# A change to a kernel

A Trainium2 kernel in raw Bass. Each change is traced through the code before it is run; then its result is given, and at the end why.

## The inputs

The reference program's inputs, by name, type and shape:

~~~text
L0_attn_x: float32 [2, 1024, 128]
L0_attn_Wq: float32 [128, 128]
L0_attn_bq: float32 [128]
L0_attn_Wk: float32 [128, 128]
L0_attn_bk: float32 [128]
L0_attn_Wv: float32 [128, 128]
L0_attn_bv: float32 [128]
L0_attn_Wp: float32 [128, 128]
L0_attn_bp: float32 [128]
L0_attn_rel_bias_table: float32 [32, 16]
L0_ffn_Wr: float32 [128, 8]
L0_ffn_norm_w: float32 [8, 128]
L0_ffn_Wg: float32 [8, 128, 256]
L0_ffn_Wu: float32 [8, 128, 256]
L0_ffn_Wd: float32 [8, 256, 128]
L0_ffn_f_norm: float32 [128]
L0_ffn_fWg: float32 [128, 64]
L0_ffn_fWu: float32 [128, 64]
L0_ffn_fWd: float32 [64, 128]
~~~

## The kernel

This version passes the check below. Parts that the changes do not touch are left out, as marked.

~~~python
from contextlib import ExitStack
import concourse.bass as bass
from concourse import mybir
F32 = mybir.dt.float32
BF16 = mybir.dt.bfloat16
U32 = mybir.dt.uint32
I32 = mybir.dt.int32
ALU = mybir.AluOpType
ACT = mybir.ActivationFunctionType
AX = mybir.AxisListType
P = 128
B, T, C = 2, 1024, 128
H, D = 16, 8
TPB = T // P
TT = B * TPB
HG = 4
FLAT = 113
NG = B * H // HG
CH = 4
NCH = TT // CH
CW = CH * P
NB = 32
NV = 3 * P
# ... lines 24 to 26 left out
VW = D + 1
E_NUM, FF, F4, CAP = 8, 256, 64, 512
STACK_IN = 9 * 16
# ... lines 30 to 38 stand in the diff
SCALE = float(D) ** -0.5
LN_EPS, RMS_EPS = 1e-5, 1e-6
# ... lines 41 to 47 left out
AV_AT = [0, 3, 1, 0, 4, 4, 3, 2, 3, 4, 3, 2]
Y_AT = (7, 4)
M_AT = (6, 22)
M_LATE = 1
S_BEFORE = [
    [0, 0, 0, 0, 0, 0, 0, 0, 0, 0, 0, 0, 0, 2, 4, 5, 6, 7, 7, 10, 11, 12, 13],
    [16, 16, 16, 16, 16, 17, 18, 20, 22, 26, 27, 28, 28, 30, 34, 34, 36, 36, 38, 41, 43, 47, 50],
    [52, 56, 56, 58, 59, 63, 66, 68, 72, 72, 75, 76, 76, 79, 79, 82, 82, 84, 86, 89, 91, 95, 98],
    [100, 104, 104, 106, 107, 111, 114, 116, 120, 120, 123, 124, 124, 127, 127, 130, 130, 132, 134, 137, 139, 143, 146],
    [148, 152, 152, 154, 155, 159, 162, 164, 168, 168, 171, 172, 172, 175, 175, 178, 178, 180, 182, 185, 187, 191, 194],
    [196, 200, 200, 202, 203, 207, 210, 212, 214, 216, 216, 219, 220, 223, 223, 226, 226, 229, 231, 233, 235, 239, 242],
    [244, 247, 248, 248, 251, 255, 259, 260, 264, 267, 269, 271, 276, 276, 279, 280, 283, 284, 287, 289, 291, 294, 296],
# ... lines 60 to 68 left out
NEAR = [n for n, u in enumerate(UNITS) if near(*u)[0] < near(*u)[1]]
# ... lines 70 to 72 left out
SPANS = [(0, TPB), (TPB, TPB + CH), (TPB + CH, TT)]
SPAN_ENDS = {end // CH - 1: i for i, (_, end) in enumerate(SPANS)}
SPAN_STARTS = {first: i for i, (first, _) in enumerate(SPANS)}
LAST_NEAR = [2, 3, 5, 7, 9, 10, 11]
# ... lines 77 to 99 stand in the diff
    *[(58 + t // 2, 1 + 2 * (t % 2), ("U", t)) for t in range(TPB)], (59, 1, ("RI", 0)),
    (61, 3, ("C", 0)), (62, 3, ("C", 1)), (63, 3, ("D", 0)), (64, 1, ("MX", 0, 0)), (64, 3, ("MX", 0, 1)),
# ... lines 102 to 104 left out
    *[(unit, 3, ("DISP", j // 2, j % 2)) for j, unit in enumerate(DISPATCH_AT)],
# ... lines 106 to 154 left out
def attention_plan():
    out = list(PROLOGUE)
    scores = score_items()
# ... lines 158 to 162 left out
PLAN = attention_plan()
ST_NO = {item: i for i, item in enumerate(x for x in PLAN if x[0] in ("ST", "FLIP", "XT", "A", "C"))}
SLOT_NO = {item: i for i, item in enumerate(x for x in PLAN if x[0] in ("PROJ", "VP", "S", "M", "Y", "B", "D", "E"))}
# ... lines 166 to 171 left out
def layer_kernel(nc, x, Wq, bq, Wk, bk, Wv, bv, Wp, bp, table, Wr, norm_w, Wg, Wu, Wd, f_norm,
                 fWg, fWu, fWd, c_wide, c_onehot, c_mask, c_rows, c_ones, out):
    ctx = ExitStack()
    with ctx:
        def sb(name, shape, dt=F32):
            return ctx.enter_context(nc.sbuf_tensor(name, shape, dt))
        def sem(name):
            return ctx.enter_context(nc.semaphore(name))
# ... lines 180 to 185 left out
        ps_slot = ctx.enter_context(nc.psum_tensor("ps_slot", [P, 2, 1024], F32))
        ps_st = ctx.enter_context(nc.psum_tensor("ps_st", [P, 3, 512], F32))
        ps_av = ctx.enter_context(nc.psum_tensor("ps_av", [P, 512], F32))
        wide = sb("wide", [P, 2 * T + 5 * P + E_NUM + TT])
        cos_t, sin_t = wide[:, 0:T], wide[:, T:2 * T]
        ident = wide[:, 2 * T:2 * T + P]
# ... lines 192 to 198 left out
        onehot = y_flat[0:NB, 0:2 * NV]
        vmask = y_flat[0:H, 2 * NV:4 * NV].rearrange("p (v n) -> p v n", v=2)
        tab = sb("tab", [NB, H])
        flip_b = sb("flip_b", [P, P], BF16)
        below_b = sb("below_b", [P, P], BF16)
        ones_b = sb("ones_b", [P, P], BF16)
        x_sb = sb("x_sb", [P, TT, C])
        w_attn = sb("w_attn", [P, 8, C])
        bcol = sb("bcol", [P, 2])
        bcol_perm = sb("bcol_perm", [P, 4])
        xn_bias = sb("xn_bias", [P, TT])
        bv_row = sb("bv_row", [P, C])
        bp_row = sb("bp_row", [P, C])
# ... lines 212 to 215 left out
        q_stack = sb("q_stack", [P, NBUF, NM, HG, CW], BF16)
# ... lines 217 to 220 left out
        part_all = sb("part_all", [P, 2, 2, 3, CW], BF16)
        token_rows = sb("token_rows", [P, TT * ROW + 60 * TT])
        y_turned = sb("y_turned", [P, 2, CW])
        acts = sb("acts", [P, 2, CW])
        probs = sb("probs", [P, PBUF, HG, 512])
        neg_max = sb("neg_max", [P, NM, HG, MT])
        max_rows = sb("max_rows", [HG * MT, NM, MAX_PARTS, P], BF16)
# ... lines 228 to 238 stand in the diff
        uT = wide[:, 0:TT * P]
        u_rows = token_rows[:, 0:TT * ROW].rearrange("p (t c) -> p t c", c=ROW)
        small = token_rows[:, TT * ROW:TT * ROW + 57 * TT]
        yT = [y_turned[:, i, :] for i in range(2)]
        f_act = [acts[0:F4, i, :] for i in range(2)] + yT
        x1 = x_sb
# ... lines 245 to 272 left out
        x_in = [sem(f"x_in{i}") for i in range(NCH)]
        w_in = sem("w_in")
        c_in = sem("c_in")
        t_in = sem("t_in")
        rope_in = sem("rope_in")
        ones_in = sem("ones_in")
        late_in = sem("late_in")
        bp_in = sem("bp_in")
        const_b = sem("const_b")
        ones_done = sem("ones_done")
# ... lines 283 to 286 left out
        xn_done = [sem(f"xn_done{c}") for c in range(NCH)]
# ... lines 288 to 293 left out
        rope_done = sem("rope_done")
        part_hi = sem("part_hi")
# ... lines 296 to 301 stand in the diff
        bswap_sb = sem("bswap_sb")
# ... lines 303 to 306 left out
        vec_out = sem("vec_out")
        toep_in = sem("toep_in")
        xb_done = sem("xb_done")
        toep_rest = sem("toep_rest")
        factors_rest = sem("factors_rest")
        zero_in = [sem(f"zero_in{i}") for i in range(2)]
        half_in = [sem(f"half_in{i}") for i in range(NM)]
        stack_in = [sem(f"stack_in{i}") for i in range(NBUF)]
        slot_full = sem("slot_full")
        slot_used = sem("slot_used")
        scores = sem("scores")
# ... lines 318 to 382 left out
        def clear_rows(eng, first, n, done):
            for st, rows in ((q_stack, (M_ROW, CLEAR)), (q_stack, (CLEAR, P)), (k_stack, (CLEAR, P))):
                eng.dma_start(st[rows[0]:rows[1], first:first + n, :, :, :].rearrange("p a h b c -> p (a h b c)").bitcast(F32),
                              bass.AP(tensor=c_ones.tensor, offset=MAX_ROWS * NBUF * HG * T // 2,
                                      ap=[[0, rows[1] - rows[0]], [1, n * HG * T // 2]])).then_inc(done, 16)
        @block.sync
        def _(sp):
            for c in range(NCH):
# ... lines 391 to 396 stand in the diff
                    n, h = (c // 2) * 4 + j, c % 2
                    ap = bass.AP(tensor=(q_parts, k_parts)[i], offset=(n * NM + h) * 3 * HG * D * CW,
                                 ap=[[CW, HG * D], [HG * D * CW, 3], [1, CW]])
                    sp.dma_start(ap, part_f[i][c % 2][HG * D * j:HG * D * (j + 1), :, :]).then_inc(done, 16)
            def store_parts(c, groups, done):
                for i in range(2):
                    store_part(c, i, groups, done)
            sp.dma_start(bp_row[:, :], bass.AP(tensor=bp.tensor, offset=0, ap=[[0, P], [1, C]])).then_inc(bp_in, 16)
            def zero_max(buf, done):
                sp.dma_start(q_stack[M_ROW:M_ROW + 3, buf, :, :, :].rearrange("p h g t -> p (h g t)").bitcast(F32),
# ... lines 407 to 412 stand in the diff
            sp.wait_ge(vec_out, 32)
            load_tiles(sp, b_all, r_vec, 0, HG, toep_in)
            load_tiles(sp, f_all, g_vec, 0, HG, factors_in)
            def stack_rows(stack, buf, row, n, halves):
                return stack[row:row + n, buf, halves[0]:halves[-1] + 1, :, :].rearrange("p h g t -> p h (g t)")
            def part_rows(parts, n, part, count, halves):
                w = HG * CW
                return bass.AP(tensor=parts, offset=((n * NM + halves[0]) * 3 + part) * D * w,
# ... lines 421 to 433 left out
            def load_stack(n):
                buf = n % NBUF
                if n >= NBUF:
                    sp.wait_ge(exp_done, scores_of(n - NBUF, NU - 1))
                load_q(n, buf, (0, 1), stack_in[buf])
                load_k(n, buf, (0, 1), stack_in[buf])
                zero_max(buf, stack_in[buf])
            def put_max(n, h):
                for a in range(MAX_PARTS):
                    sp.wait_ge(mrows_sb[h], MAX_PARTS * n + a + 1)
                    dst = q_stack[M_ROW + a:M_ROW + a + 1, n % NBUF, h, :, :]
                    sp.dma_start(dst.rearrange("a g (t p) -> a (g t) p", p=P),
                                 max_rows[:, h, a, :]).then_inc(mrows_in[h], 16)
            for c in range(2):
                store_part(c, 0, (0,), first_out[0])
                store_part(c, 1, (0,), first_out[1])
                sp.wait_ge(first_out[0], 16 * (c + 1))
# ... lines 451 to 464 stand in the diff
                if n == 2:
                    store_parts(3, range(4), parts_out[3])
                put_max(n, 1)
                if n == 2:
                    for c in (2, 3):
                        sp.wait_ge(parts_out[c], PART_OUT)
                if n + 2 < NG:
                    load_stack(n + 2)
                if n == 1:
                    store_parts(2, range(4), parts_out[2])
                if n == 3:
                    for e in range(0, E_NUM, 2):
                        sp.dma_start(slots[e * CAP:(e + 2) * CAP, :], c_rows[:, :]).then_inc(init_out, 16)
                    for e in range(B * T // CAP):
                        sp.dma_start(parts[2 * e * CAP:2 * (e + 1) * CAP, :], c_rows[:, 0:C]).then_inc(zero_out, 16)
            sp.wait_ge(exp_done, scores_of(NG - 2, NU - 1))
            for dst, src in ((wg_all, Wg), (wu_all, Wu)):
                sp.dma_start(dst, src.rearrange("e h f -> h e f")).then_inc(ew_in, 16)
            sp.dma_start(wd_all, Wd.rearrange("e (c p) h -> p (e c) h", p=P)).then_inc(ew_in, 16)
            def load_slots(e, i):
                src = slots[bass.ds(e * CAP, CAP), :].rearrange("(p j) c -> p j c", j=4)
                sp.dma_start(slot_in[i], src).then_inc(es_in[i], 16)
            sp.wait_ge(dispatched, 2 * TT * 16)
            load_slots(0, 0)
            load_slots(1, 1)
            def more_slots(e, i):
                sp.wait_ge(ewt_done, 2 * (e - 1))
                sp.sem_inc(slots_free, 1)
# ... lines 493 to 496 left out
            for i in range(2):
                sp.wait_ge(scattered[i], 64 * E_NUM // 2)
            pairs = parts[0:2 * B * T, :].rearrange("(t p k) c -> p t k c", p=P, k=2)
            for c in range(NCH):
                r = slice(c * CH, (c + 1) * CH)
                sp.dma_start(both[:, r, :, :], pairs[:, r, :, :]).then_inc(both_in[c], 16)
            for c in range(NCH):
                r = slice(c * CH, (c + 1) * CH)
                sp.wait_ge(sum_done, c + 1)
                sp.dma_start(out_tiles[:, r, :], x1[:, r, :]).then_inc(out_done, 16)
            sp.wait_ge(out_done, 16 * NCH)
# ... lines 508 to 513 stand in the diff
            pool.dma_start(fn_col[:, :], f_norm.rearrange("(p a) -> p a", a=1)).then_inc(late_in, 16)
            pool.dma_start(e_norm[:, :], norm_w.rearrange("e h -> h e"), allow_slow_non_contiguous=True).then_inc(late_in, 16)
            pool.dma_start(fw[:, 0:F4], fWg[:, :]).then_inc(fw_in, 16)
            pool.dma_start(fw[:, F4:2 * F4], fWu[:, :]).then_inc(fw_in, 16)
            pool.dma_start(fw[0:F4, 2 * F4:2 * F4 + C], fWd[:, :]).then_inc(fw_in, 16)
# ... lines 519 to 541 stand in the diff
                lo, hi, fo = near(qb, kt)
                pr = probs[:, u % PBUF, :, lo:hi]
                pool.wait_ge(exp_done, scores_of(n, u))
                if fo == 0:
                    diag = probs[:, u % PBUF, :, lo:lo + P]
# ... lines 547 to 577 left out
            for what in PLAN:
# ... lines 579 to 587 left out
                elif kind == "ADD":
                    add_halves(*what[1:])
                elif kind == "REST":
                    take_first(*what[1:])
# ... lines 592 to 598 stand in the diff
                        near_product(n, u)
# ... lines 600 to 603 left out
            pool.wait_ge(zero_out, 16 * (B * T // CAP))
            def scatter_rows(e, i):
                pool.wait_ge(eo_done, 6 * (e + 1))
                for j in range(4):
                    pool.indirect_dma_start(parts[:, :], bass.IndirectOffsetOnAxis(ap=e_tok[:, i, j:j + 1], axis=0),
                                            e_out[i][:, j, :], None, bounds_check=2 * (B * T + 2 * CAP) - 1,
# ... lines 610 to 612 left out
            for i in range(2):
                pool.wait_ge(scattered[i], 64 * E_NUM // 2)
# ... lines 615 to 628 stand in the diff
                plain = w_attn[:, 4 + i, :].rearrange("p (n d g) -> p n d g", g=HG, d=D)
                other = w_attn[:, 6 + i, :].rearrange("p (n d g) -> p n d g", g=HG, d=D)
                act.activation(plain, src, ACT.Copy).then_inc(swapped, 1)
                for a in range(2):
                    d0, d1 = a * D // 2, (1 - a) * D // 2
                    act.activation(other[:, :, d0:d0 + D // 2, :], src[:, :, d1:d1 + D // 2, :], ACT.Copy).then_inc(swapped, 1)
            act.wait_ge(c_in, 48)
            act.activation(flip_b[:, :], flip, ACT.Copy).then_inc(const_b, 1)
            act.activation(below_b[:, :], below, ACT.Copy).then_inc(const_b, 1)
# ... lines 638 to 646 stand in the diff
            def evacuate(what, dst):
                act.wait_ge(scores, ST_NO[what] + 1)
                act.activation(dst, ps_st[:, ST_NO[what] % 3, :], ACT.Copy).then_inc(exp_done, 1)
            def take_high(c, i):
# ... lines 651 to 658 stand in the diff
                act.activation(u_rows[:, t, 0:C], x_sb[:, t, :], ACT.Identity, bias=xn_bias[:, t:t + 1],
                               scale=rstd[:, 1, t:t + 1]).then_inc(u_done, 1)
            def take_middle(c, i):
                act.wait_ge(rest_done, 2 * c + i + 1)
                act.activation(part_f[i][c % 2][:, 1, :], qk_rest[i], ACT.Copy).then_inc(part_mid, 1)
# ... lines 664 to 667 left out
            for what in PLAN:
                kind = what[0]
                if kind == "XN":
                    if what[1]:
# ... lines 672 to 690 stand in the diff
                elif kind == "FLIP":
                    evacuate(what, f_all[:, what[1] * 512:(what[1] + 1) * 512])
                elif kind == "A":
                    c = what[1]
                    act.wait_ge(slot_full, SLOT_NO["B", c - 2] + 1 if c >= 2 else SLOT_NO["VP", NCH - 1] + 1)
                    evacuate(what, yT[c % 2])
                elif kind == "C":
                    evacuate(what, uT[:, what[1] * CW:(what[1] + 1) * CW])
                elif kind == "X":
                    token_exp(what[1])
                elif what[0] == "ST":
                    n, u, g = what[1:]
                    c0 = first_col(*UNITS[u])
# ... lines 704 to 709 stand in the diff
                elif what[0] == "EVAC":
# ... lines 711 to 714 left out
                    act.activation(y_raw[:, qb, :], ps_av[:, :], ACT.Copy).then_inc(y_evac, 1)
            for kind, c in FALLBACK:
                if kind == "F":
# ... lines 718 to 720 left out
                    act.activation(tmp_g[0:F4, c % 2, :], ps_st[0:F4, 2 * (c % 2), :], ACT.Gelu).then_inc(f_gelu, 1)
            def turned(e, i):
# ... lines 723 to 725 left out
                act.activation(slotT[i], ps_slot[:, 0, i * 512:(i + 1) * 512], ACT.Copy).then_inc(eT_sb, 1)
            def gelu(e, c):
# ... lines 728 to 730 left out
                act.activation(tmp_g[:, c, :], ps_st[:, c, :], ACT.Gelu).then_inc(e_gelu, 1)
            act.wait_ge(f_act_done, NCH)
# ... lines 733 to 749 left out
        @block.tensor
# ... lines 751 to 759 stand in the diff
                          start=True, stop=True).then_inc(vec_ps, 1)
            pe.wait_ge(c_in, 48)
# ... lines 762 to 775 stand in the diff
                if k == 1:
                    pe.wait_ge(vec_done, 2)
                elif k == 0:
# ... lines 779 to 791 stand in the diff
                t, heads = SUNITS[su]
# ... lines 793 to 795 left out
                for j, g in enumerate(heads):
                    o = s_offset(t, j)
                    b0 = max(0, t * P - FLAT + 1)
                    for lo in range(0, w, 512):
# ... lines 800 to 803 left out
                        if nlo < nhi:
                            f0 = nlo - (t - 1) * P
                            mm = pe.matmul(ps_slot[:, slot, o + nlo:o + nhi], flip_b[:, :],
                                           b_of[:, n % (H // HG), g, f0:f0 + nhi - nlo], start=False, stop=True)
                mm.then_inc(slot_full, 1)
            b_of = b_all[:, :].rearrange("p (n g c) -> p n g c", n=H // HG, g=HG)
            def turn_tokens(what):
# ... lines 811 to 813 left out
                if kind == "A":
                    pe.wait_ge(slot_used, SLOT_NO["Y", c // 2 * 4 + 3, c % 2] + 1)
                else:
                    pe.wait_ge(u_done, CH * (c + 1))
                for t in range(CH):
                    src = y_all[:, c * CH + t, :, :].rearrange("p a c -> p (a c)") if kind == "A" \
                        else u_rows[:, c * CH + t, 0:C]
                    mm = pe.transpose(ps_st[:, i % 3, t * P:(t + 1) * P], src, ident)
                mm.then_inc(scores, 1)
            def token_unit(what, k, slot):
                kind, c = what
                pe.wait_ge(slot_used, k - 1)
                if kind == "B":
                    pe.wait_ge(exp_done, ST_NO["A", c] + 1)
                    for t in range(CH):
                        mm = pe.matmul(ps_slot[:, slot, t * P:(t + 1) * P], yT[c % 2][:, t * P:(t + 1) * P],
                                       w_attn[:, 3, :], start=True, stop=True)
                elif kind == "D":
                    pe.wait_ge(late_in, 48)
                    first, end = SPANS[c]
                    for t in range(end - first):
                        tile = first + t
                        if tile % CH == 0:
                            pe.wait_ge(exp_done, ST_NO["C", tile // CH] + 1)
                        mm = pe.matmul(ps_slot[:, slot, t * E_NUM:(t + 1) * E_NUM], uT[:, tile * P:(tile + 1) * P],
                                       router[:, :], start=True, stop=True)
                else:
# ... lines 841 to 845 left out
                    for t in range(1, end):
                        lo = max(first, t)
                        mm = pe.matmul(ps_slot[:, slot, (lo - first) * E_NUM:w], ones_b[:, :],
                                       sel_b[:, (lo - t) * E_NUM:(end - t) * E_NUM], start=False, stop=(t == end - 1))
                mm.then_inc(slot_full, 1)
            for what in PLAN:
                kind, k = what[0], SLOT_NO.get(what, 0)
                slot = k % 2
                if kind == "XT":
                    turn_xn(what)
                elif kind == "PROJ":
                    project(what[1], what[2], k)
                elif kind == "VP":
                    project_values(what[1], k)
                elif kind in ("A", "C"):
# ... lines 861 to 867 stand in the diff
                    c0 = first_col(qb, kt)
                    i = ST_NO[what]
# ... lines 870 to 872 left out
                    pe.matmul(ps_st[:, i % 3, c0:512], k_stack[:, n % NBUF, kt // CH, g, kt % CH * P:(kt % CH + 1) * P],
                              q_stack[:, n % NBUF, qb, g, c0:512],
                              start=True, stop=True).then_inc(scores, 1)
                elif kind == "FLIP":
# ... lines 877 to 880 left out
                    pe.matmul(ps_st[:, i % 3, :], flip, f_all[:, j * 512:(j + 1) * 512], start=True,
                              stop=True).then_inc(scores, 1)
                elif kind == "AV":
# ... lines 884 to 893 left out
                    if u == 0 and n in (0, NG // 2):
                        pe.wait_ge(v_done, NCH // 2 if n == 0 else NCH)
# ... lines 896 to 900 left out
                    for g in range(HG):
                        mm = pe.matmul(ps_av[32 * g:32 * g + VW, c0:512], v_all[:, n, kt, g, :],
                                       probs[:, u % PBUF, g, c0:512], start=(u in (0, CH)), stop=(u in (CH - 1, NU - 1)),
                                       skip_group_check=True)
                    mm.then_inc(av_done, 1)
                elif kind == "S":
                    n, su = what[1:]
                    if n == 0:
                        pe.wait_ge(half_in[0 if SUNITS[su][0] < MT else 1], HALF_IN)
                        if su == 0:
                            pe.wait_ge(const_b, 2)
                            pe.wait_ge(zero_in[0], 48)
                            pe.wait_ge(ones_in, 16)
                            pe.wait_ge(toep_in, 16)
# ... lines 915 to 922 stand in the diff
                    pe.wait_ge(slot_used, max(k - 1, SLOT_NO["S", n, M_AT[h]] + 1))
                    pe.transpose(ps_slot[0:HG * MT, slot, 0:P],
                                 neg_max[:, h, :, :].rearrange("p g t -> p (g t)"), ident).then_inc(slot_full, 1)
                elif kind == "Y":
# ... lines 927 to 929 left out
                    for t in range(CH):
                        mm = pe.transpose(ps_slot[:, slot, t * P:(t + 1) * P], y_raw[:, qb, t * P:(t + 1) * P], ident)
                    mm.then_inc(slot_full, 1)
                elif kind in ("B", "D", "E"):
                    token_unit(what, k, slot)
            for what in FALLBACK:
                kind, c = what
                if kind == "F":
                    if c == 0:
                        pe.wait_ge(fw_done, 1)
                        pe.wait_ge(exp_done, len(ST_NO))
# ... lines 941 to 946 left out
                else:
                    pe.wait_ge(slot_used, len(SLOT_NO))
                    pe.wait_ge(f_act_done, c + 1)
                    for t in range(CH):
                        tile = c * CH + t
                        mm = pe.matmul(ps_slot[:, tile // 8, (tile % 8) * C:(tile % 8 + 1) * C],
                                       f_act[c][0:F4, t * P:(t + 1) * P], fw[0:F4, 2 * F4:2 * F4 + C],
                                       start=True, stop=True)
                    mm.then_inc(f_ps, 1)
            def turn(e, i, n):
# ... lines 957 to 959 left out
                for j in range(4):
                    mm = pe.transpose(ps_slot[:, 0, i * 512 + j * P:i * 512 + (j + 1) * P], slot_in[i][:, j, 0:C], ident)
                mm.then_inc(eT_ps, 1)
            def gate_up(e, i, c):
# ... lines 964 to 968 left out
                up = ps_st[:, 2, :] if c == 0 else ps_av[:, :]
                pe.matmul(up, wgu[i][:, FF + c * P:FF + (c + 1) * P], slotT[i], start=True,
                          stop=True).then_inc(gu_ps, 1)
            def down(e, i):
                pe.wait_ge(e_gated, 2 * (e + 1))
                for j in range(4):
                    for c in range(2):
                        mm = pe.matmul(ps_slot[:, 1, i * 512 + j * C:i * 512 + (j + 1) * C],
                                       gated[i][:, c, j * P:(j + 1) * P],
# ... lines 978 to 984 stand in the diff
            turn(1, 1, 0)
            gate_up(0, 0, 1)
            pe.wait_ge(base_done, TT)
# ... lines 988 to 1001 left out
        def _(dve):
# ... lines 1003 to 1019 left out
            def first_norm():
# ... lines 1021 to 1025 left out
                dve.wait_ge(st_done, TT)
                for t in range(TT):
                    dve.bn_aggr(mv[:, t, :], stats[:, t, :]).then_inc(mv_done, 1)
                dve.wait_ge(mv_done, TT)
# ... lines 1030 to 1033 left out
            def normalise_first():
                for t in range(CH):
                    dve.tensor_scalar(xn[0][:, t, :], x_sb[:, t, :], mv[:, t, 0:1], rstd[:, 0, t:t + 1],
                                      ALU.subtract, ALU.mult).then_inc(xn_done[0], 1)
            def vectors():
                dve.wait_ge(vec_exp, 1)
                dve.wait_ge(t_in, 48)
                dve.tensor_tensor(g_sb, g_sb, vmask[:, 0, :], ALU.mult).then_inc(vec_done, 1)
                dve.tensor_tensor(r_sb, ps_slot[0:H, 1, 512:512 + NV], vmask[:, 1, :], ALU.add).then_inc(vec_done, 1)
                dve.wait_ge(bswap_ps, 1)
                dve.tensor_copy(bcol_perm[:, :], ps_av[:, 0:4]).then_inc(bswap_sb, 1)
            def rotate(c, i, k):
                tok, n = (c % 2) * CW, 2 * c + i
                dve.wait_ge(slot_full, k + 1)
# ... lines 1048 to 1065 stand in the diff
                for n in range(4):
                    src = ps_slot[:, k % 2, 0:512].rearrange("p (t n g d) -> p n t g d", t=CH, n=4, g=HG)[:, n, :, :, :]
                    add = bass.AP(tensor=bv_row, offset=n * HG * D, ap=[[C, P], [0, CH], [D, HG], [1, D]])
                    ins = dve.tensor_tensor(v_all[:, b * 4 + n, kt:kt + CH, :, 0:D], src, add, ALU.add)
# ... lines 1070 to 1072 left out
            def clear_outputs():
                dve.wait_ge(bswap_sb, 1)
                dve.memset(ps_av[:, :], 0.0).then_inc(av_zero, 1)
            def attention_unit(what, k):
                kind = what[0]
                here = k % 2
                if kind == "S":
# ... lines 1080 to 1084 left out
                    dve.wait_ge(slot_full, k + 1)
                    dve.tensor_reduce(neg_max[:, t // MT, heads[0]:heads[-1] + 1, t % MT], src, AX.X, ALU.max,
                                      negate=True).then_inc(slot_used, 1)
                elif kind == "M":
# ... lines 1089 to 1095 left out
                    dve.tensor_tensor(max_rows[:, h, 1, :], turned, max_rows[:, h, 0, :],
                                      ALU.subtract).then_inc(mrows_sb[h], 1)
                    dve.wait_ge(mrows_sb[h], MAX_PARTS * n + 2)
                    dve.sem_inc(slot_used, 1)
                else:
                    n, qb = what[1:]
                    src = ps_slot[:, here, 0:512].rearrange("p (t g c) -> p t g c", t=CH, g=HG)
                    dve.wait_ge(slot_full, k + 1)
# ... lines 1104 to 1111 left out
            def last_near(u):
                lo, hi, fo = near(*UNITS[u])
                dve.wait_ge(exp_done, scores_of(NG - 1, u))
                pr = probs[:, u % PBUF, :, lo:hi]
                f_last = f_all[:, :].rearrange("p (n g c) -> p n g c", n=H // HG, g=HG)[:, H // HG - 1, :, fo:fo + hi - lo]
                dve.scalar_tensor_tensor(out=pr, in0=pr, scalar=BIG, in1=f_last, op0=ALU.min,
                                         op1=ALU.mult).then_inc(last_near_done, 1)
# ... lines 1119 to 1125 stand in the diff
                tiles = range(c * CH, (c + 1) * CH)
                if piece == 0:
                    dve.wait_ge(slot_used, k + 1)
                    for t in tiles:
                        dve.bn_stats(stats[:, t, :], x_sb[:, t, :]).then_inc(st_done, 1)
# ... lines 1131 to 1136 left out
            def second_norm(b, piece):
# ... lines 1138 to 1140 left out
                if piece == 0:
                    if b == 0:
                        dve.wait_ge(part_lo, 2 * NCH)
# ... lines 1144 to 1398 left out
def shape_constants():
# ... lines 1400 to 1410 left out
    wide = np.concatenate([np.cos(ang), np.sin(ang) * sign, k == m, k < m, plain, swap, k + m == P - 1,
# ... lines 1412 to 1416 left out
    onehot = np.zeros((NB, 2, NV), np.float32)
# ... lines 1418 to 1450 left out
~~~

## The check

Each version is built for the chip and then run in the instruction-level simulator with its race detector on. The run must end, and the outputs must be finite and agree with the reference within bounds. A version can fail by a data race, a semaphore race, a deadlock, NaN or inf, wrong values, a read of memory that it has not written, or a refusal by the build. The simulator fills memory that was never written with NaN and refuses most reads of bytes that still belong to an earlier tile.

## Change 1, to the kernel above

~~~diff
--- before.py
+++ after.py
@@ -30,9 +30,9 @@
 HALF_IN = 8 * 16
 NM = 2
 MT = TPB // NM
-PART_OUT, REST_OUT = 8 * 16, 6 * 16
+PART_OUT, REST_OUT, NEXT_OUT = 8 * 16, 4 * 16, 4 * 16
 MAX_PARTS = 2
-WARM_FIRST, WARM_PROJ, WARM_SLOTS = 48, 24, 8
+WARM_FIRST, WARM_PROJ, WARM_SLOTS = 24, 10, 8
 NBUF = 3
 PBUF = 4
 ROW = C + 4
@@ -77,23 +77,24 @@
 N_FLIP = H * 2 * P // 512
 FALLBACK = [("F", 0), ("F", 1), ("F", 2), ("F", 3), ("G", 0), ("G", 1), ("G", 2), ("G", 3)]
 PROLOGUE = [("LN",), ("XN", 0), ("XN", 1), ("XT", 0), ("VEC",), ("ZERO",), ("XN", 2),
-            ("PROJ", 0, 0), ("HI", 0, 0), ("REST", 0, 0), ("PROJ", 0, 1), ("XT", 1), ("MID", 0, 0), ("HI", 0, 1),
-            ("REST", 0, 1), ("LO", 0, 0), ("VP", 0), ("MID", 0, 1), ("LO", 0, 1),
-            ("PROJ", 1, 0), ("HI", 1, 0), ("REST", 1, 0), ("PROJ", 1, 1), ("XT", 2), ("XN", 3), ("MID", 1, 0), ("HI", 1, 1),
-            ("REST", 1, 1), ("LO", 1, 0), ("VP", 1), ("MID", 1, 1), ("LO", 1, 1), ("PROJ", 2, 0), ("PROJ", 2, 1),
-            ("XT", 3), ("VP", 2), ("FLIP", 0), ("FLIP", 1), ("BP",), ("LOAD",)]
+            ("PROJ", 0, 0), ("HI", 0, 0), ("REST", 0, 0), ("XT", 1), ("PROJ", 0, 1), ("LOAD",), ("MID", 0, 0), ("HI", 0, 1),
+            ("REST", 0, 1), ("LO", 0, 0), ("XT", 2), ("MID", 0, 1), ("LO", 0, 1),
+            ("PROJ", 1, 0), ("HI", 1, 0), ("REST", 1, 0), ("PROJ", 1, 1), ("XN", 3), ("MID", 1, 0), ("HI", 1, 1),
+            ("REST", 1, 1), ("LO", 1, 0), ("PROJ", 2, 0), ("MID", 1, 1), ("LO", 1, 1), ("ADD", 2, 0), ("PROJ", 2, 1),
+            ("XT", 3), ("VP", 0), ("ADD", 2, 1), ("VP", 1)]
 def after_unit(*places):
     out = {}
     for unit, g, *items in places:
         out[unit, g] = out.get((unit, g), []) + items
     return out
 EXTRAS = after_unit(
+    (0, 0, ("FLIP", 0), ("FLIP", 1)),
     *[(unit, 3, ("FLIP", j)) for unit, j in ((3, 2), (4, 3), (6, 4), (8, 5), (10, 6), (11, 7))],
-    (0, 1, ("HI", 2, 0), ("REST", 2, 0)), (0, 3, ("MID", 2, 0), ("HI", 2, 1)), (1, 1, ("REST", 2, 1), ("LO", 2, 0)),
-    (1, 3, ("MID", 2, 1)), (2, 1, ("LO", 2, 1)),
-    (5, 1, ("PROJ", 3, 0), ("ADD", 3, 0)), (6, 1, ("HI", 3, 0), ("REST", 3, 0)), (7, 1, ("PROJ", 3, 1), ("MID", 3, 0)),
-    (7, 3, ("ADD", 3, 1)), (8, 1, ("HI", 3, 1), ("LO", 3, 0), ("REST", 3, 1)), (9, 1, ("MID", 3, 1), ("VP", 3)),
-    (10, 1, ("LO", 3, 1)),
+    (2, 3, ("HI", 2, 0), ("REST", 2, 0)), (3, 1, ("MID", 2, 0), ("HI", 2, 1)), (3, 2, ("REST", 2, 1), ("LO", 2, 0)),
+    (4, 1, ("MID", 2, 1)), (4, 3, ("LO", 2, 1)), (5, 1, ("VP", 2)),
+    (6, 1, ("PROJ", 3, 0), ("ADD", 3, 0)), (7, 1, ("HI", 3, 0), ("REST", 3, 0)), (8, 1, ("PROJ", 3, 1), ("MID", 3, 0)),
+    (8, 3, ("ADD", 3, 1)), (9, 1, ("HI", 3, 1), ("LO", 3, 0), ("REST", 3, 1)), (10, 1, ("MID", 3, 1), ("VP", 3)),
+    (11, 1, ("LO", 3, 1)), *[(unit, 1, ("BP", c)) for c, unit in enumerate((26, 29, 32, 35))],
     (45, 1, ("A", 0)), (46, 3, ("B", 0)), (47, 1, ("BN", 0, 0)), (47, 3, ("BN", 0, 1)),
     (53, 1, ("A", 1)), (54, 3, ("B", 1)), (55, 1, ("BN", 1, 0)), (55, 3, ("BN", 1, 1)),
     (56, 1, ("RS", 0, 0)), (56, 3, ("RS", 0, 1), ("RS", 0, 2)), (57, 1, ("RS", 0, 3), ("UB", 0)),
@@ -228,11 +229,14 @@
         y_raw = sb("y_raw", [P, 2, 512])
         y_rcp = sb("y_rcp", [P, 2, CH, HG])
         pro = probs[:, :, :, :].rearrange("p a b c -> p (a b c)")
-        xn = [acts[:, i, :].rearrange("p (t c) -> p t c", t=CH) for i in range(2)]
-        xnT = [y_turned[:, i, :] for i in range(2)]
+        xn = [probs[:, 0, c, :].rearrange("p (t c) -> p t c", t=CH) for c in range(NCH)]
+        xnT = [y_turned[:, i, :] for i in range(2)] + [acts[:, i, :] for i in range(2)]
         rope_a, rope_b = token_rows[:, 0:CW], token_rows[:, CW:2 * CW]
+        third_a, third_b = [[probs[:, 2 + j, i, :] for i in range(2)] for j in range(2)]
         qk_f = [token_rows[:, (2 + i) * CW:(3 + i) * CW] for i in range(2)]
+        qk_of = [qk_f, qk_f, [y_raw[:, i, :] for i in range(2)], qk_f]
         qk_rest = [token_rows[:, (4 + i) * CW:(5 + i) * CW] for i in range(2)]
+        warm_b = part_all[:, 1, 1, 2, :]
         part_f = [[part_all[:, i, j, :, :] for j in range(2)] for i in range(2)]
         g_sb = y_raw[0:H, 0, 0:NV]
         r_sb = y_raw[0:H, 1, 0:NV // 2].bitcast(BF16)
@@ -296,6 +300,7 @@
         rest_done = sem("rest_done")
         part_mid = sem("part_mid")
         part_lo = sem("part_lo")
+        next_out = sem("next_out")
         parts_out = [sem(f"parts_out{c}") for c in range(NCH)]
         v_done = sem("v_done")
         bswap_ps = sem("bswap_ps")
@@ -391,6 +396,7 @@
                 sp.dma_start(x_sb[:, c * CH:(c + 1) * CH, :], x_tiles[:, c * CH:(c + 1) * CH, :]).then_inc(x_in[c], 16)
             for i, w in enumerate((Wq, Wk, Wv, Wp)):
                 sp.dma_start(w_attn[:, i, :], w[:, :]).then_inc(w_in, 16)
+            sp.dma_start(wide[:, 0:2 * T], c_wide[:, 0:2 * T]).then_inc(rope_in, 16)
             def store_part(c, i, groups, done):
                 sp.wait_ge(part_lo, 2 * c + i + 1)
                 for j in groups:
@@ -407,6 +413,7 @@
                              c_ones[3:6, 0:HG * T // 2]).then_inc(done, 16)
             sp.dma_start(k_stack[M_ROW:CLEAR, :, :, :, :].rearrange("p a h b c -> p (a h b c)").bitcast(F32),
                          c_ones[:, :]).then_inc(ones_in, 16)
+            clear_rows(sp, 0, 2, zero_in[0])
             sp.wait_ge(vec_done, 2)
             for dst, vec in ((r_vec, r_sb), (g_vec, g_sb)):
                 sp.dma_start(dst[:, :], vec).then_inc(vec_out, 16)
@@ -451,14 +458,17 @@
                 load_q(0, 0, (c,), half_in[c])
                 sp.wait_ge(first_out[1], 16 * (c + 1))
                 load_k(0, 0, (c,), half_in[c])
-            store_parts(0, (1, 2, 3), parts_out[0])
-            store_parts(1, (1, 2, 3), parts_out[1])
+            for c in range(2):
+                store_parts(c, (1,), next_out)
             put_max(0, 0)
+            sp.wait_ge(next_out, NEXT_OUT)
+            load_stack(1)
+            for c in range(2):
+                store_parts(c, (2, 3), parts_out[c])
+            clear_rows(sp, 2, 1, zero_in[1])
+            put_max(0, 1)
             for c in range(2):
                 sp.wait_ge(parts_out[c], REST_OUT)
-            sp.wait_ge(zero_in[1], 48)
-            load_stack(1)
-            put_max(0, 1)
             load_stack(2)
             for n in range(1, NG):
                 put_max(n, 0)
@@ -508,6 +518,7 @@
         @block.gpsimd
         def _(pool):
             pool.memset(ones_b[:, :], 1.0).then_inc(ones_done, 1)
+            pool.memset(warm_b, 1.0).then_inc(ones_done, 1)
             pool.memset(v_all[:, :, :, :, D:D + 1], 1.0).then_inc(fixed, 1)
             pool.wait_ge(w_in, 64)
             pool.dma_start(router[:, :], Wr[:, :]).then_inc(late_in, 16)
@@ -519,23 +530,29 @@
             def add_halves(c, i):
                 n = 2 * c + i
                 pool.wait_ge(rope_half, 2 * n + 2)
-                pool.wait_ge(rest_done, 2 * (c - 1) + i + 1)
-                pool.tensor_tensor(qk_f[i], rope_a, rope_b, ALU.add).then_inc(rope_done, 1)
+                if c == 2:
+                    pool.wait_ge(vec_out, 32)
+                    pool.tensor_tensor(qk_of[c][i], third_a[i], third_b[i], ALU.add).then_inc(rope_done, 1)
+                else:
+                    pool.wait_ge(rest_done, 2 + i + 1)
+                    pool.tensor_tensor(qk_of[c][i], rope_a, rope_b, ALU.add).then_inc(rope_done, 1)
             def take_first(c, i):
                 pool.wait_ge(part_hi, 2 * c + i + 1)
                 if c >= 1:
                     pool.wait_ge(part_lo, 2 * (c - 1) + i + 1)
-                pool.tensor_tensor(qk_rest[i], qk_f[i], part_f[i][c % 2][:, 0, :], ALU.subtract).then_inc(rest_done, 1)
+                pool.tensor_tensor(qk_rest[i], qk_of[c][i], part_f[i][c % 2][:, 0, :], ALU.subtract).then_inc(rest_done, 1)
             def take_second(c, i):
                 pool.wait_ge(part_mid, 2 * c + i + 1)
                 pool.tensor_tensor(part_f[i][c % 2][:, 2, :], qk_rest[i], part_f[i][c % 2][:, 1, :],
                                    ALU.subtract).then_inc(part_lo, 1)
-            def add_out_bias():
-                pool.wait_ge(bp_in, 16)
-                for c in range(NCH):
-                    pool.wait_ge(xn_done[c], CH)
-                bp_all = bass.AP(tensor=bp_row, offset=0, ap=[[C, P], [0, TT], [1, C]])
-                pool.tensor_tensor(x_sb[:, :, :], x_sb[:, :, :], bp_all, ALU.add).then_inc(xb_done, 1)
+            def add_out_bias(c):
+                if c == 0:
+                    pool.wait_ge(bp_in, 16)
+                    for i in range(NCH):
+                        pool.wait_ge(xn_done[i], CH)
+                x_c = x_sb[:, c * CH:(c + 1) * CH, :]
+                bp_all = bass.AP(tensor=bp_row, offset=0, ap=[[C, P], [0, CH], [1, C]])
+                pool.tensor_tensor(x_c, x_c, bp_all, ALU.add).then_inc(xb_done, 1)
             f_of = f_all[:, :].rearrange("p (n g c) -> p n g c", n=H // HG, g=HG)
             def near_product(n, u):
                 qb, kt = UNITS[u]
@@ -592,7 +609,7 @@
                 elif kind == "LO":
                     take_second(*what[1:])
                 elif kind == "BP":
-                    add_out_bias()
+                    add_out_bias(what[1])
                 elif kind == "ST":
                     n, u, g = what[1:]
                     if g == HG - 1 and u in NEAR and not (n == NG - 1 and u in LAST_NEAR):
@@ -615,14 +632,12 @@
         @block.scalar
         def _(act):
             act.dma_start(wide[:, 2 * T:], c_wide[:, 2 * T:]).then_inc(c_in, 16)
+            act.dma_start(onehot, c_onehot[:, :]).then_inc(t_in, 16)
+            act.dma_start(tab[:, :], table[:, :]).then_inc(t_in, 16)
             act.dma_start(bcol[:, 0:1], bq.rearrange("(p a) -> p a", a=1)).then_inc(c_in, 16)
             act.dma_start(bcol[:, 1:2], bk.rearrange("(p a) -> p a", a=1)).then_inc(c_in, 16)
-            act.dma_start(onehot, c_onehot[:, :]).then_inc(t_in, 16)
-            act.dma_start(tab[:, :], table[:, :]).then_inc(t_in, 16)
             act.dma_start(vmask, c_mask[:, :, :]).then_inc(t_in, 16)
-            act.dma_start(wide[:, 0:2 * T], c_wide[:, 0:2 * T]).then_inc(rope_in, 16)
             act.dma_start(bv_row[:, :], bass.AP(tensor=bv.tensor, offset=0, ap=[[0, P], [1, C]])).then_inc(rope_in, 16)
-            clear_rows(act, 0, 1, zero_in[0])
             act.wait_ge(w_in, 64)
             for i in range(2):
                 src = w_attn[:, i, :].rearrange("p (n g d) -> p n d g", g=HG, d=D)
@@ -638,9 +653,7 @@
             def normalise(c):
                 for t in range(c * CH, (c + 1) * CH):
                     act.wait_ge(bias_done, 1)
-                    if c >= 2:
-                        act.wait_ge(scores, ST_NO["XT", c - 2] + 1)
-                    act.activation(xn[c % 2][:, t % CH, :], x_sb[:, t, :], ACT.Identity, bias=xn_bias[:, t:t + 1],
+                    act.activation(xn[c][:, t % CH, :], x_sb[:, t, :], ACT.Identity, bias=xn_bias[:, t:t + 1],
                                    scale=rstd[:, 0, t:t + 1]).then_inc(xn_done[c], 1)
             act.wait_ge(vec_ps, 2)
             act.activation(g_sb, ps_slot[0:H, 1, 0:NV], ACT.Exp, scale=SCALE).then_inc(vec_exp, 1)
@@ -651,8 +664,9 @@
                 act.wait_ge(rope_done, 2 * c + i + 1)
                 if c >= 2:
                     act.wait_ge(first_out[i], 32)
+                    act.wait_ge(next_out, NEXT_OUT)
                     act.wait_ge(parts_out[c - 2], REST_OUT)
-                act.activation(part_f[i][c % 2][:, 0, :], qk_f[i], ACT.Copy).then_inc(part_hi, 1)
+                act.activation(part_f[i][c % 2][:, 0, :], qk_of[c][i], ACT.Copy).then_inc(part_hi, 1)
             def norm_row(t):
                 if t == 0:
                     act.wait_ge(roots_done, 1)
@@ -672,19 +686,15 @@
                         normalise(what[1])
                 elif kind == "XT":
                     c = what[1]
-                    if c >= 2:
-                        act.wait_ge(slot_full, SLOT_NO["VP", c - 2] + 1)
-                    evacuate(what, xnT[c % 2])
+                    evacuate(what, xnT[c])
                 elif kind == "HI":
                     take_high(*what[1:])
                 elif kind == "MID":
                     take_middle(*what[1:])
                 elif kind == "LOAD":
                     act.wait_ge(vec_out, 32)
-                    act.wait_ge(half_in[1], HALF_IN)
                     load_tiles(act, b_all, r_vec, HG, H - HG, toep_rest)
                     load_tiles(act, f_all, g_vec, HG, H - HG, factors_rest)
-                    clear_rows(act, 1, 2, zero_in[1])
                 elif kind == "U":
                     if what[1] < TPB:
                         norm_row(what[1])
@@ -704,6 +714,8 @@
                     unit = NU * n + u
                     if g == 0 and unit >= PBUF:
                         act.wait_ge(av_done, unit - PBUF + 1)
+                    elif g == 0 and unit >= 2:
+                        act.wait_ge(rope_done, 6)
                     act.wait_ge(scores, ST_NO[what] + 1)
                     act.activation(probs[:, u % PBUF, g, c0:512], ps_st[:, ST_NO[what] % 3, c0:512], ACT.Exp,
                                    scale=SCALE).then_inc(exp_done, 1)
@@ -751,9 +763,9 @@
         def _(pe):
             def keep_warm(n, bank):
                 with pe.Fori(0, n):
-                    pe.matmul(bank, ones_b[:, :], ones_b[:, :], start=True, stop=True)
-            pe.wait_ge(ones_done, 1)
-            keep_warm(WARM_FIRST, ps_st[:, 2, 0:P])
+                    pe.matmul(bank, ones_b[:, :], warm_b, start=True, stop=True)
+            pe.wait_ge(ones_done, 2)
+            keep_warm(WARM_FIRST, ps_st[:, 2, :])
             pe.wait_ge(t_in, 48)
             for v in range(2):
                 pe.matmul(ps_slot[0:H, 1, v * 512:v * 512 + NV], tab[:, :], onehot[:, v * NV:(v + 1) * NV],
@@ -762,14 +774,14 @@
             for i in range(2):
                 mm = pe.matmul(ps_av[:, 2 * i:2 * i + 2], swap[:, i * P:(i + 1) * P], bcol[:, :], start=True, stop=True)
             mm.then_inc(bswap_ps, 1)
-            keep_warm(WARM_PROJ, ps_st[:, 2, 0:P])
+            keep_warm(WARM_PROJ, ps_st[:, 2, :])
             def turn_xn(what):
                 c, i = what[1], ST_NO[what]
                 pe.wait_ge(xn_done[c], CH)
                 if i >= 3:
                     pe.wait_ge(exp_done, i - 2)
                 for t in range(CH):
-                    mm = pe.transpose(ps_st[:, i % 3, t * P:(t + 1) * P], xn[c % 2][:, t, :], ident)
+                    mm = pe.transpose(ps_st[:, i % 3, t * P:(t + 1) * P], xn[c][:, t, :], ident)
                 mm.then_inc(scores, 1)
             def project(c, i, k):
                 pe.wait_ge(exp_done, ST_NO["XT", c] + 1)
@@ -779,13 +791,13 @@
                     pe.wait_ge(swapped, 6)
                 elif k >= 2:
                     pe.wait_ge(slot_used, k - 1)
-                pe.matmul(ps_slot[:, k % 2, 0:512], w_attn[:, 4 + i, :], xnT[c % 2], start=True, stop=True)
-                pe.matmul(ps_slot[:, k % 2, 512:1024], w_attn[:, 6 + i, :], xnT[c % 2], start=True,
+                pe.matmul(ps_slot[:, k % 2, 0:512], w_attn[:, 4 + i, :], xnT[c], start=True, stop=True)
+                pe.matmul(ps_slot[:, k % 2, 512:1024], w_attn[:, 6 + i, :], xnT[c], start=True,
                           stop=True).then_inc(slot_full, 1)
             def project_values(c, k):
                 pe.wait_ge(slot_used, k - 1)
                 for t in range(CH):
-                    mm = pe.matmul(ps_slot[:, k % 2, t * P:(t + 1) * P], xnT[c % 2][:, t * P:(t + 1) * P],
+                    mm = pe.matmul(ps_slot[:, k % 2, t * P:(t + 1) * P], xnT[c][:, t * P:(t + 1) * P],
                                    w_attn[:, 2, :], start=True, stop=True)
                 mm.then_inc(slot_full, 1)
             def s_unit(n, k, su):
@@ -861,7 +873,7 @@
                     turn_tokens(what)
                 elif kind == "WARM":
                     pe.wait_ge(y_evac, 2 * NG)
-                    keep_warm(what[1], ps_av[:, 0:P])
+                    keep_warm(what[1], ps_av[:, :])
                 elif kind == "ST":
                     n, u, g = what[1:]
                     qb, kt = UNITS[u]
@@ -915,8 +927,9 @@
                     elif su == 0:
                         pe.wait_ge(stack_in[n % NBUF], STACK_IN * fill_of(n))
                         if n == 1:
+                            pe.wait_ge(toep_rest, 16)
+                        elif n == 2:
                             pe.wait_ge(zero_in[1], 48)
-                            pe.wait_ge(toep_rest, 16)
                     s_unit(n, k, su)
                 elif kind == "M":
                     n, h = what[1:]
@@ -978,7 +991,7 @@
                                        wd_all[:, bass.ds(2 * e + c, 1), :].rearrange("p a c -> p (a c)"),
                                        start=(c == 0), stop=(c == 1))
                 mm.then_inc(eo_ps, 1)
-            keep_warm(WARM_SLOTS, ps_av[:, 0:P])
+            keep_warm(WARM_SLOTS, ps_av[:, :])
             pe.wait_ge(base_done, TT // 2)
             turn(0, 0, 0)
             gate_up(0, 0, 0)
@@ -1048,18 +1061,19 @@
                 if n == 0:
                     dve.wait_ge(bswap_sb, 1)
                     dve.wait_ge(rope_in, 32)
-                else:
-                    dve.wait_ge(rope_done, n)
-                dve.scalar_tensor_tensor(out=rope_a, in0=ps_slot[:, k % 2, 0:512], scalar=bcol_perm[:, i:i + 1],
+                elif c != 2:
+                    dve.wait_ge(rope_done, n if i or c < 2 else 4)
+                a, b = (third_a[i], third_b[i]) if c == 2 else (rope_a, rope_b)
+                dve.scalar_tensor_tensor(out=a, in0=ps_slot[:, k % 2, 0:512], scalar=bcol_perm[:, i:i + 1],
                                          in1=cos_t[:, tok:tok + CW], op0=ALU.add, op1=ALU.mult).then_inc(rope_half, 1)
-                dve.scalar_tensor_tensor(out=rope_b, in0=ps_slot[:, k % 2, 512:1024], scalar=bcol_perm[:, 2 + i:3 + i],
+                dve.scalar_tensor_tensor(out=b, in0=ps_slot[:, k % 2, 512:1024], scalar=bcol_perm[:, 2 + i:3 + i],
                                          in1=sin_t[:, tok:tok + CW], op0=ALU.add, op1=ALU.mult).then_inc(rope_half, 1)
                 dve.wait_ge(rope_half, 2 * n + 2)
                 dve.sem_inc(slot_used, 1)
-                if c < 3:
+                if c < 2:
                     if c:
                         dve.wait_ge(rest_done, 2 * (c - 1) + i + 1)
-                    dve.tensor_tensor(qk_f[i], rope_a, rope_b, ALU.add).then_inc(rope_done, 1)
+                    dve.tensor_tensor(qk_f[i], a, b, ALU.add).then_inc(rope_done, 1)
             def values(c, k):
                 dve.wait_ge(slot_full, k + 1)
                 b, kt = c // 2, (c % 2) * CH
@@ -1119,7 +1133,7 @@
             def add_rows(c, k):
                 x_c = x_sb[:, c * CH:(c + 1) * CH, :]
                 dve.wait_ge(slot_full, k + 1)
-                dve.wait_ge(xb_done, 1)
+                dve.wait_ge(xb_done, c + 1)
                 dve.tensor_tensor(x_c, ps_slot[:, k % 2, 0:CW].rearrange("p (t c) -> p t c", t=CH), x_c,
                                   ALU.add).then_inc(slot_used, 1)
             def row_stats(c, piece, k):
~~~

### Trace

1. Hunks in order.
- Constants: `REST_OUT` becomes 4*16, `NEXT_OUT` 4*16 is new, warm counts fall.
- `PROLOGUE`/`EXTRAS`: XT and VP move, `("ADD", 2, i)` goes to Pool, LOAD moves earlier, FLIP 0/1 go after unit 0, BP becomes four pieces.
- Buffers: `xn` is `probs[:, 0, c]`, `xnT[2:4]` is `acts`, `third_a/b` are `probs` slots 2 and 3, `qk_of[2]` is `y_raw`, `warm_b` is `part_all[:, 1, 1, 2, :]`.
- Semaphore `next_out`.
- SP: the rope load, `clear_rows(sp, 0, 2, zero_in[0])`, split stores, `clear_rows(sp, 2, 1, zero_in[1])`; `sp.wait_ge(zero_in[1], 48)` is removed.
- Pool: `warm_b` memset, `add_halves`, `take_first`, `add_out_bias(c)`.
- ACT: DMA order, normalise, take_high, XT, LOAD, and a `rope_done` 6 wait from unit 2.
- PE: 512-column warm matmuls; `zero_in[1]` wait moves from n==1 to n==2.
- DVE: `rotate` split, `xb_done` c+1.

2. Counts. `next_out`: two chunks, two operands, one group is 4 DMAs, 64. `parts_out[0]` and `[1]`: two operands, groups 2 and 3, 4 DMAs, 64. `parts_out[2]`, `[3]`: 8 DMAs, 128 = `PART_OUT`. `zero_in[0]` and `zero_in[1]` each get three DMAs, 48. `rope_in`: one SP and one ACT DMA, 32. `t_in`: 48. All agree with their waits.

3. `xn` in `probs` slot 0. Could exp of unit 0 overwrite an `xn` chunk still being transposed? ACT runs `evacuate(("XT", 3), ...)` earlier in the plan and waits there for `scores`, incremented by the last transpose; PE matmuls complete in order. By unit 0 all four transposes have ended. Normalise needs no reuse wait now, since c=2 and c=3 have their own bytes.

4. `third_a/b`. DVE n=4 writes `probs[:, 2, 0]` and `probs[:, 3, 0]`; n=5 writes index 1 of each. Pool adds after `rope_half` 10 and 12, raising `rope_done` to 5 and 6. ACT waits `rope_done` 6 at g 0 of unit 2, before the first exp into slot 2. Could Pool's fifth increment overtake DVE's fourth? Pool's `REST 1,1` stands earlier in the plan and waits `part_hi` 4, which ACT gives after `rope_done` 4. No semaphore race here.

5. `rope_a/b` at c=3. n=6 waits `rope_done` 4, the last DVE add that read them, and n=7 waits 7, given by `ADD 3,0`. Pool's write of `qk_f[i]` waits `rest_done` 3+i, after the `REST 1,i` read; HI 1 precedes it through `part_hi`. Sound.

6. `y_raw` as `qk_of[2]`. `g_sb` and `r_sb` live there; Pool waits `vec_out` 32, both vector DMAs. The later overwrite is EVAC on ACT. For `y_raw[:, 0]` ACT passed `MID 2,0` at (3,1), waiting `rest_done` 5, before AV of unit 3 can be evacuated. For `y_raw[:, 1]`, evacuated after unit 11, `MID 2,1` at (4,1) has waited 6. ACT's HI reads are ordered by the same `rest_done`.

7. `xnT`. `yT` overwrites `y_turned` at A 0 only after `slot_full` for VP 3; VP 0 and 1 precede it on PE. VP 0 and VP 1 stand in the prologue, so AV of n=0 finds `v_done` 2.

8. `warm_b`. PE waits `ones_done` 2. The first later write is `LO 1,1`, downstream of PROJ 1,1, which follows both early warm loops on PE. `LO 3,1` reaches PE through the stores and `stack_in`. Any further alias of `part_all` would stand in left-out lines, so the late warm reads cannot be fully judged. The moving operand of 512 columns fills exactly one bank; the WARM loop follows `y_evac` 2*NG.

9. Possible deadlock: HI 2,0 at (2,3) needs `parts_out[0]` 64. SP issues those stores after `put_max(0, 0)`, which needs M(0,0), placed after S 6; the first 13 S units precede item 0. SP then waits `next_out`, and in `store_part` for `part_lo` counts that it has already passed. `put_max(0, 1)` comes after the stores, so the later M(0,1) does not block HI 2. No cycle appears in the printed lines.

10. Removed wait, buffer 1. `clear_rows` writes `q_stack[M_ROW:CLEAR, first:first+n]`; `load_stack` ends with `zero_max`, which writes `q_stack[M_ROW:M_ROW+3, buf]`. Do these rows overlap? `k_stack[M_ROW:CLEAR]` is filled from `c_ones[:, :]`, and `zero_max` reads `c_ones[3:6]`, so CLEAR - M_ROW is at least 6: the three rows lie inside the cleared ones. For buf 1 the clear counts on `zero_in[0]`. PE's S 0 of n=0 waits `zero_in[0]` 48; `put_max(0, 0)` waits `mrows_sb[0]`, downstream of that S. So `load_stack(1)` is ordered.

11. Buffer 2. SP issues `clear_rows(sp, 2, 1, zero_in[1])`, then `put_max(0, 1)`, waits `parts_out[0]` and `parts_out[1]` at 64, then `load_stack(2)`. Since 2 < NBUF, its `exp_done` wait is skipped. Does any wait imply `zero_in[1]`? `mrows_sb[1]` comes from M(0,1), work of n=0, whose PE waits are `half_in`, `zero_in[0]`, `ones_in`, `toep_in`. `parts_out` counts stores issued before the clear. The only printed wait on `zero_in[1]` is PE's at n==2, far later. Thus nothing printed orders the clear's write of `q_stack[M_ROW:M_ROW+3, 2]` before `zero_max(2)`'s write of the same bytes.

12. Does the common SP queue close it? The Trainium skill's page on DMA bandwidth and descriptors states that two DMAs through one engine or queue are not ordered in their writes; the completion semaphore is the ordering available. The two transfers also differ in row count, so their spread over engines may differ. Equal zero data, if so, would not remove the overlapping unordered writes.

13. BP: each piece adds to its own x rows after all `xn_done`, and `add_rows` waits `xb_done` c+1. LOAD still waits `vec_out` 32; dropping `half_in[1]` removes only a delay, as the loads touch `b_all` and `f_all`.

14. Weighing: counts, aliases and order hold in the printed lines except step 11. The removed `sp.wait_ge(zero_in[1], 48)` leaves two DMA writes to `q_stack` buffer 2 unordered. The forecast is a data race, with the remaining doubt resting on the detector treating one queue's DMAs as ordered.

Verdict before the run: it fails with a data race (chance of passing: 22 in 100).

### Result

The version failed with a data race.

~~~text
RaceCondition: Single-core race (core 0)
WRITE(q_stack) without proper synchronization with prior op WRITE(q_stack) that updates zero_in1 to 16, but this WRITE only waited on zero_in1 >= 0. Both are SDMA packets (numbered per (queue, engine) ring, over the whole run, in the order their producers registered them): prior is packets on HWDGE queue of SP (qSPDynamicHW) engines 0,1,2,3,4,5,6,7 (#61 on engine 0); current is packets on HWDGE queue of SP (qSPDynamicHW) engines 0,1,2 (#74 on engine 0): same ring (engine 0), but no packet from #61 up to (not including) #74 carries DMB or WB, and a bit on the later packet itself orders nothing  [cut]
Prior Instruction I-134 :  SP DMACopy out=[dt.float32@q_stack_set+446464:[[6144, 8], [1, 2048]]] in=[dt.float32@in_c_ones_dram_set+18432:[[0, 8], [1, 2048]]] queue=qSPDynamicHW mode=Copy oob_is_err=True cce_op=AluOpType.bypass single_packet=False ant_dge_precooked=True  update:S[zero_in1]+=16
Current Instruction I-151 :  SP DMACopy out=[dt.float32@q_stack_set+446464:[[6144, 3], [1, 2048]]] in=[dt.float32@in_c_ones_dram_set+18432:[[6144, 3], [1, 2048]]] queue=qSPDynamicHW mode=Copy oob_is_err=True cce_op=AluOpType.bypass single_packet=False ant_dge_precooked=True  update:S[stack_in2]+=16
~~~

## Trying a fix

Step 11 found this fault: prior I-134 is the clear of eight `q_stack` rows, raising `zero_in1`; current I-151 is `zero_max` on three of them, raising `stack_in2`. SP must wait for `zero_in[1]` at 48 before `load_stack(2)`; `load_stack(1)` is already ordered through step 10.

~~~diff
--- before.py
+++ after.py
@@ -470,4 +470,5 @@
             for c in range(2):
                 sp.wait_ge(parts_out[c], REST_OUT)
+            sp.wait_ge(zero_in[1], 48)
             load_stack(2)
             for n in range(1, NG):
~~~

All three clears of buffer 2 have landed once `zero_in[1]` is 48, so `zero_max` can no longer meet them. The count holds, and the clears are issued earlier on SP with nothing later needed to finish them, so no deadlock follows. PE's wait at n == 2 stays valid. The remaining risk is a second fault in the moved buffers or in left-out lines, which the early stop hid; the traced orders make it the smaller chance. Chance of passing: 84 in 100.

The patched version passed the check.

The run confirms that the restored wait orders the clears of buffer 2 before `load_stack(2)`; the patched version was not run on a chip. The patch cures the fault with one line. It gives up the overlap of the clears with that load: SP holds back the load and its later DMAs until all three clears land. For n = 2 the wait could also stand in `load_stack`, before `zero_max(buf, stack_in[buf])`, if `load_q` and `load_k` write none of the cleared rows. Their rows stand in left-out lines, and that placement was not run.

## Why change 1 failed

The rule is that two DMAs on one queue and ring are not ordered in their writes; the Trainium skill's DMA page says that the full completion semaphore orders them. Before the change `sp.wait_ge(zero_in[1], 48)` stood ahead of `load_stack(1)` and so covered both buffers.

Both writes read `c_ones` from one offset, one repeating a row, the other taking three. If those rows are equal, likely zeros, either order leaves the same bytes on a chip. Their contents are not printed, so harm is open.

The trace in hindsight. The forecast was right. Step 11 decided it, and step 12 supplied the rule. Step 1's "warm counts fall" is false for one of three: `WARM_SLOTS` stays 8, while 48 becomes 24 and 24 becomes 10. Step 11's list of PE waits for n=0 omits `pe.wait_ge(const_b, 2)` and the `slot_used` wait of kind "M"; neither touches `zero_in[1]`. Step 9's placement of M(0,0) and step 8's doubt about further aliases rested on left-out lines. The failing run settles step 14's doubt: the detector does not order the writes of one queue's DMAs. It also confirms step 12's guess on spread, engines 0 to 7 against 0 to 2. Step 10's finding that buffer 1 was ordered is borne out: the patched version passed with no wait on `zero_in[0]` added.

To carry over. When a change moves a wait or the DMA it guards, check for every buffer that each later DMA over bytes that the earlier one writes is still ordered after the earlier one's full count, by its own engine's wait or through another engine's, even on one queue.
